# Start-up reordering in a fused attention and FFN block kernel: first-chunk transposes, staged weight splitting and folded-bias products interleaved with the first projections

A Trainium2 kernel in raw Bass, reviewed for correctness before it was run.

## The reference

~~~python
import numpy as np
import jax
import jax.numpy as jnp
def _softmax(x, axis=-1):
    return jax.nn.softmax(x, axis=axis)
def _gelu(x):
    return jax.nn.gelu(x, approximate=True)
def _silu(x):
    return jax.nn.silu(x)
def _sigmoid(x):
    return jax.nn.sigmoid(x)
def _layernorm(x, axis=-1, eps=1e-05):
    m = jnp.mean(x, axis=axis, keepdims=True)
    v = jnp.var(x, axis=axis, keepdims=True)
    return (x - m) / jnp.sqrt(v + eps)
def _scatter_add(tgt, idx, src, axis=0):
    return tgt.at[idx].add(src)
def _segment_sum(src, seg, n):
    return jax.ops.segment_sum(src, seg, n)
kernel_name = 'mk_seq_preln_d1_jaxref_r2_288565'
def setup_inputs(seed: int=0):
    np.random.seed(seed)
    _w = jnp.asarray
    def _L0_attn_setup():
        import jax, jax.numpy as jnp
        import numpy as np
        D_MODEL = 512
        N_HEADS = 16
        D_HEAD = D_MODEL // N_HEADS
        EPS = 1e-05
        def _forward(x, ln_g, ln_b, W_qkv, b_qkv, W_gate, b_gate, W_proj, b_proj):
            B, T, D = x.shape
            H, d = (N_HEADS, D_HEAD)
            mu = jnp.mean(x, axis=-1, keepdims=True)
            var = jnp.mean((x - mu) ** 2, axis=-1, keepdims=True)
            x_norm = (x - mu) * jax.lax.rsqrt(var + EPS) * ln_g + ln_b
            qkv = x_norm @ W_qkv + b_qkv
            q, k, v = jnp.split(qkv, 3, axis=-1)
            gate = jax.nn.sigmoid(x @ W_gate + b_gate)
            gate = gate / (jnp.mean(gate, axis=-1, keepdims=True) + EPS)
            q = (q * gate).reshape(B, T, H, d)
            k = (k * gate).reshape(B, T, H, d)
            v = v.reshape(B, T, H, d)
            q = jax.nn.relu(q.astype(jnp.float32)) ** 2 + EPS
            k = jax.nn.relu(k.astype(jnp.float32)) ** 2 + EPS
            v = v.astype(jnp.float32)
            qT = jnp.transpose(q, (1, 0, 2, 3))
            kT = jnp.transpose(k, (1, 0, 2, 3))
            vT = jnp.transpose(v, (1, 0, 2, 3))
            def step(carry, inp):
                kv_s, k_s = carry
                q_t, k_t, v_t = inp
                kv_s = kv_s + k_t[..., :, None] * v_t[..., None, :]
                k_s = k_s + k_t
                num = jnp.einsum('bhd,bhdm->bhm', q_t, kv_s)
                den = jnp.einsum('bhd,bhd->bh', q_t, k_s)[..., None] + EPS
                return ((kv_s, k_s), num / den)
            init = (jnp.zeros((B, H, d, d), jnp.float32), jnp.zeros((B, H, d), jnp.float32))
            _, outT = jax.lax.scan(step, init, (qT, kT, vT))
            out = jnp.transpose(outT, (1, 0, 2, 3)).astype(x.dtype).reshape(B, T, D)
            return out @ W_proj + b_proj
        key = jax.random.key(seed)
        ks = jax.random.split(key, 7)
        B, T = (4, 1024)
        s = 1.0 / np.sqrt(D_MODEL)
        return {'x': jax.random.normal(ks[0], (B, T, D_MODEL), dtype=jnp.float32), 'ln_g': jnp.ones((D_MODEL,), jnp.float32), 'ln_b': jnp.zeros((D_MODEL,), jnp.float32), 'W_qkv': jax.random.normal(ks[1], (D_MODEL, 3 * D_MODEL), jnp.float32) * s, 'b_qkv': jnp.zeros((3 * D_MODEL,), jnp.float32), 'W_gate': jax.random.normal(ks[2], (D_MODEL, D_MODEL), jnp.float32) * s, 'b_gate': jnp.zeros((D_MODEL,), jnp.float32), 'W_proj': jax.random.normal(ks[3], (D_MODEL, D_MODEL), jnp.float32) * s, 'b_proj': jnp.zeros((D_MODEL,), jnp.float32)}
    _L0_attn_in = _L0_attn_setup()
    def _L0_ffn_setup():
        import jax, jax.numpy as jnp
        import numpy as np
        D_MODEL, D_FF, RANK = (512, 2048, 128)
        B, S = (4, 2048)
        key = jax.random.key(seed)
        ks = jax.random.split(key, 7)
        return {'x': jax.random.normal(ks[0], (B, S, D_MODEL), dtype=jnp.float32), 'U1': jax.random.normal(ks[1], (D_MODEL, RANK), dtype=jnp.float32) * 0.02, 'V1': jax.random.normal(ks[2], (RANK, D_FF), dtype=jnp.float32) * 0.02, 'b1': jnp.zeros((D_FF,), dtype=jnp.float32), 'U2': jax.random.normal(ks[3], (D_FF, RANK), dtype=jnp.float32) * 0.02, 'V2': jax.random.normal(ks[4], (RANK, D_MODEL), dtype=jnp.float32) * 0.02, 'b2': jnp.zeros((D_MODEL,), dtype=jnp.float32)}
    _L0_ffn_in = _L0_ffn_setup()
    _d = {'L0_attn_x': _L0_attn_in['x'], 'L0_attn_ln_g': _L0_attn_in['ln_g'], 'L0_attn_ln_b': _L0_attn_in['ln_b'], 'L0_attn_W_qkv': _L0_attn_in['W_qkv'], 'L0_attn_b_qkv': _L0_attn_in['b_qkv'], 'L0_attn_W_gate': _L0_attn_in['W_gate'], 'L0_attn_b_gate': _L0_attn_in['b_gate'], 'L0_attn_W_proj': _L0_attn_in['W_proj'], 'L0_attn_b_proj': _L0_attn_in['b_proj'], 'L0_ffn_U1': _L0_ffn_in['U1'], 'L0_ffn_V1': _L0_ffn_in['V1'], 'L0_ffn_b1': _L0_ffn_in['b1'], 'L0_ffn_U2': _L0_ffn_in['U2'], 'L0_ffn_V2': _L0_ffn_in['V2'], 'L0_ffn_b2': _L0_ffn_in['b2']}
    _x0 = _d['L0_attn_x']
    _d['L0_attn_x'] = jax.random.normal(jax.random.fold_in(jax.random.key(seed), 1), (4, 2048, 512), dtype=_x0.dtype)
    del _x0
    return _d
def reference(L0_attn_x, L0_attn_ln_g, L0_attn_ln_b, L0_attn_W_qkv, L0_attn_b_qkv, L0_attn_W_gate, L0_attn_b_gate, L0_attn_W_proj, L0_attn_b_proj, L0_ffn_U1, L0_ffn_V1, L0_ffn_b1, L0_ffn_U2, L0_ffn_V2, L0_ffn_b2):
    def _L0_attn_ref(x, ln_g, ln_b, W_qkv, b_qkv, W_gate, b_gate, W_proj, b_proj):
        import jax, jax.numpy as jnp
        import numpy as np
        D_MODEL = 512
        N_HEADS = 16
        D_HEAD = D_MODEL // N_HEADS
        EPS = 1e-05
        def _forward(x, ln_g, ln_b, W_qkv, b_qkv, W_gate, b_gate, W_proj, b_proj):
            B, T, D = x.shape
            H, d = (N_HEADS, D_HEAD)
            mu = jnp.mean(x, axis=-1, keepdims=True)
            var = jnp.mean((x - mu) ** 2, axis=-1, keepdims=True)
            x_norm = (x - mu) * jax.lax.rsqrt(var + EPS) * ln_g + ln_b
            qkv = x_norm @ W_qkv + b_qkv
            q, k, v = jnp.split(qkv, 3, axis=-1)
            gate = jax.nn.sigmoid(x @ W_gate + b_gate)
            gate = gate / (jnp.mean(gate, axis=-1, keepdims=True) + EPS)
            q = (q * gate).reshape(B, T, H, d)
            k = (k * gate).reshape(B, T, H, d)
            v = v.reshape(B, T, H, d)
            q = jax.nn.relu(q.astype(jnp.float32)) ** 2 + EPS
            k = jax.nn.relu(k.astype(jnp.float32)) ** 2 + EPS
            v = v.astype(jnp.float32)
            qT = jnp.transpose(q, (1, 0, 2, 3))
            kT = jnp.transpose(k, (1, 0, 2, 3))
            vT = jnp.transpose(v, (1, 0, 2, 3))
            def step(carry, inp):
                kv_s, k_s = carry
                q_t, k_t, v_t = inp
                kv_s = kv_s + k_t[..., :, None] * v_t[..., None, :]
                k_s = k_s + k_t
                num = jnp.einsum('bhd,bhdm->bhm', q_t, kv_s)
                den = jnp.einsum('bhd,bhd->bh', q_t, k_s)[..., None] + EPS
                return ((kv_s, k_s), num / den)
            init = (jnp.zeros((B, H, d, d), jnp.float32), jnp.zeros((B, H, d), jnp.float32))
            _, outT = jax.lax.scan(step, init, (qT, kT, vT))
            out = jnp.transpose(outT, (1, 0, 2, 3)).astype(x.dtype).reshape(B, T, D)
            return out @ W_proj + b_proj
        return _forward(x, ln_g, ln_b, W_qkv, b_qkv, W_gate, b_gate, W_proj, b_proj)
    def _L0_ffn_ref(x, U1, V1, b1, U2, V2, b2):
        import jax, jax.numpy as jnp
        import numpy as np
        D_MODEL, D_FF, RANK = (512, 2048, 128)
        B, S = (4, 2048)
        P = jnp.einsum('bsd,dr->bsr', x, U1)
        H = jax.nn.gelu(jnp.einsum('bsr,rf->bsf', P, V1) + b1)
        Q = jnp.einsum('bsf,fr->bsr', H, U2)
        return jnp.einsum('bsr,rd->bsd', Q, V2) + b2
    x = L0_attn_x
    x = x + _L0_attn_ref(_layernorm(x, axis=-1), L0_attn_ln_g, L0_attn_ln_b, L0_attn_W_qkv, L0_attn_b_qkv, L0_attn_W_gate, L0_attn_b_gate, L0_attn_W_proj, L0_attn_b_proj)
    x = x + _L0_ffn_ref(_layernorm(x, axis=-1), L0_ffn_U1, L0_ffn_V1, L0_ffn_b1, L0_ffn_U2, L0_ffn_V2, L0_ffn_b2)
    return x
_drawn_inputs = setup_inputs
def setup_inputs(seed=0):
    import zlib
    import numpy as np
    out = dict(_drawn_inputs(seed))
    spreads = {'L0_attn_ln_g': (1.0, 0.2),
     'L0_attn_ln_b': (0.0, 0.1),
     'L0_attn_b_qkv': (0.0, 0.1),
     'L0_attn_b_gate': (0.0, 0.8),
     'L0_attn_b_proj': (0.0, 0.1),
     'L0_ffn_b1': (0.0, 0.8),
     'L0_ffn_b2': (0.0, 0.594)}
    factors = {'L0_ffn_U1': 5.451, 'L0_ffn_V1': 5.467, 'L0_ffn_U2': 3.935, 'L0_ffn_V2': 4.232}
    for name, (base, spread) in spreads.items():
        noise = np.random.default_rng([zlib.crc32(name.encode()), seed]).standard_normal(out[name].shape)
        drawn = base * np.exp(spread * noise) if base else spread * noise
        out[name] = jnp.asarray(drawn.astype(out[name].dtype))
    for name, factor in factors.items():
        out[name] = (out[name] * factor).astype(out[name].dtype)
    return out
~~~

## The kernel before

This version passed the check below.

Parts that the change does not touch are left out, as marked.

~~~python
import concourse.bass as bass
from concourse import mybir
from contextlib import ExitStack
F32 = mybir.dt.float32
F32R = mybir.dt.float32r
ALU = mybir.AluOpType
ACT = mybir.ActivationFunctionType
AX = mybir.AxisListType
P = 128
BATCHES = 4
SEQ = 2048
DM = 512
HEAD = 32
DFF = 2048
RANK = 128
KT = DM // P
HPG = P // HEAD
FT = DFF // P
PAIRS = FT // 2
CHUNKS = BATCHES * SEQ // P
POSITIONS = SEQ // P
GROUP = 2 * P
GROUPS = CHUNKS // 2
EPS = 1e-5
NH = DM // HEAD
# ... lines 26 to 61 left out
def block_kernel(nc, x, ln_g, ln_b, w_qkv, b_qkv, w_gate, b_gate, w_proj, b_proj,
                 u1, v1, b1, u2, v2, b2, out, carry_dram):
    ctx = ExitStack()
    with ctx:
        def sb(name, shape, dt=F32):
            return ctx.enter_context(nc.sbuf_tensor(name, shape, dt))
        def sb_over(name, over, shape, dt):
            with nc.sbuf_tensor(name, shape, F32) as first:
                pass
            return first, sb(over, shape, dt)
        def sem(name):
            return ctx.enter_context(nc.semaphore(name))
# ... lines 74 to 79 left out
        GATE, KEY, QUERY, VALUE = range(4)
# ... lines 81 to 86 left out
        causal = causal_r[:, :].bitcast(F32)
        ident = sb("ident", [P, P])
        minus_half, eps_col = sb("minus_half", [P, 1]), sb("eps_col", [P, 1])
        xs = sb("xs", [P, 4, DM])
# ... lines 91 to 106 left out
        den = sb("den", [P, 3, NH])
        zt_hi, zt_lo = sb("zt_hi", [P, KT, P], F32R), sb("zt_lo", [P, KT, P], F32R)
        key_t_hi, key_t_lo = sb("key_t_hi", [P, KT, P], F32R), sb("key_t_lo", [P, KT, P], F32R)
        ot_hi, ot_lo = key_t_hi, key_t_lo
        query_bd_hi = sb("query_bd_hi", [P, KT, HPG, P], F32R)
        query_bd_lo = sb("query_bd_lo", [P, KT, HPG, P], F32R)
        state_bd = sb("state_bd", [P, 4, KT, P])
        probs = sb("probs", [P, 2, HPG * P])
        x1t_hi, x1t_lo = sb("x1t_hi", [P, KT, GROUP], F32R), sb("x1t_lo", [P, KT, GROUP], F32R)
        pt_hi, pt_lo = sb("pt_hi", [P, GROUP], F32R), sb("pt_lo", [P, GROUP], F32R)
        qt_hi, qt_lo = pt_hi, pt_lo
        h_hi = sb("h_hi", [P, 2, 2 * GROUP], F32R)
        h_full, h_lo = sb_over("h_full", "h_lo", [P, 2, 2 * GROUP], F32R)
        lnb_wide = probs[:, 0, :].rearrange("p (k n) -> p k n", k=KT)
        def bank(name):
            return ctx.enter_context(nc.psum_tensor(name, [P, DM], F32))
        ps_a = bank("ps_a")
        ps_b = bank("ps_b")
        ps_t = bank("ps_t")
        ps_c = bank("ps_c")
        ps_d = bank("ps_d")
        ps_h = [bank("ps_h0"), bank("ps_h1")]
        ps_q = bank("ps_q")
        names = """vectors_turned cols_ready stage_hi stage_lo stage_bias bias_done consts_pool state_zero query_zero
            biases late_biases vectors wide bias_ready
            x_stats x_small z_ready xb_ready tz_done zt_hi_ready zt_ready
            gate_done gate_evac gate_sig gate_scale_ready
            key_done key_steps key_ready key_hi_ready key_lo_ready
            query_done query_steps query_ready value_done value_ready
            sums_done den_steps tk_done key_t_hi_ready key_t_ready tq_done query_t_ready
            query_bd_hi_ready query_bd_ready
            scores_done probs_ready state_done state_ready ot_done ot_hi_ready ot_ready
            y_done x1_steps x1_small z1_ready x1b_ready tx_done x1t_hi_ready x1t_ready
            p_done pt_hi_ready pt_ready h_done h_full_ready h_hi_ready h_lo_ready
            qacc_done qt_hi_ready qt_ready result_done result_ready carry_in""".split()
        s = {n: sem(n) for n in names}
        x_in = [sem(f"x_in{i}") for i in range(4)]
        stored = [sem(f"stored{i}") for i in range(4)]
        carry_out = [sem(f"carry_out{i}") for i in range(4)]
        stage_in = [sem(f"stage_in{i}") for i in range(6)]
        wq_v = w_qkv.rearrange("(k p) n -> k p n", p=P)
        wg_v = w_gate.rearrange("(k p) n -> k p n", p=P)
        tiles = [(wg_v[k, :, :], wx_hi[:, k, GATE, :], wx_lo[:, k, GATE, :], None, None) for k in range(KT)]
        for group, third in ((KEY, 1), (QUERY, 0), (VALUE, 2)):
            tiles += [(wq_v[k, :, third * DM:(third + 1) * DM], wx_hi[:, k, group, :],
                       wx_lo[:, k, group, :], k, group) for k in range(KT)]
        wp_v = w_proj.rearrange("(k p) n -> k p n", p=P)
        tiles += [(wp_v[k, :, :], wp_hi[:, k, :], wp_lo[:, k, :], None, None) for k in range(KT)]
        flat = "p k n -> p (k n)"
        tiles.append((u1.rearrange("(k p) n -> p k n", p=P), u1_hi[:, :, :].rearrange(flat),
                      u1_lo[:, :, :].rearrange(flat), None, None))
        for i in range(FT // 4):
            four = slice(4 * i, 4 * i + 4)
            tiles.append((v1[:, i * DM:(i + 1) * DM], v1_hi[:, four, :].rearrange(flat),
                          v1_lo[:, four, :].rearrange(flat), None, None))
        for i in range(FT // 4):
            four = slice(4 * i, 4 * i + 4)
            tiles.append((u2[i * DM:(i + 1) * DM, :].rearrange("(k p) n -> p k n", p=P),
                          u2_hi[:, four, :].rearrange(flat), u2_lo[:, four, :].rearrange(flat), None, None))
        tiles.append((v2, v2_hi[:, :], v2_lo[:, :], None, None))
        FIRST = 4 * KT
        early_tiles = [range(FIRST, FIRST + 3), range(FIRST + 7, FIRST + 9)]
        late_tiles = [range(FIRST + 3, FIRST + 7), range(FIRST + 9, len(tiles))]
        def stage(t):
            i = t % 6
            return x1s[:, i, :] if i < 4 else h_full[:, i - 4, :]
        with_bias = [t for t, tile in enumerate(tiles) if tile[4] is not None]
        bias_order = [KEY, QUERY, VALUE]
        block = ctx.enter_context(nc.Block())
        @block.sync
        def _(sp):
            def load_x(c):
                if not c.exists:
                    return
                wait(sp, s["x1_steps"], Chunk(c.p, c.off - 4).done(3, 1))
                sp.dma_start(xs[:, c.slot, :], x[c.slot, bass.ds(c.row, P), :]).then_inc(x_in[c.slot], 16)
            def store(c):
                sp.wait_ge(s["result_ready"], c.done())
                sp.dma_start(out[c.slot, bass.ds(c.row, P), :], x1s[:, c.slot, :]).then_inc(stored[c.slot], 16)
            at = 0
            for v, k in ((b1, FT), (ln_g, KT), (ln_b, KT)):
                sp.dma_start(vector_rows[at:at + k, :], v.rearrange("(k p) -> k p", p=P))\
                    .then_inc(s["vectors"], 16)
                at += k
            def load_tiles(ts):
                for t in ts:
                    src, slot = tiles[t][0], stage(t)
                    if t >= 6:
                        sp.wait_ge(s["stage_lo"], t - 5)
                        used = sum(w <= t - 6 for w in with_bias)
                        if used:
                            sp.wait_ge(s["stage_bias"], used)
                    dst = slot if len(src.shape) == 2 else slot.rearrange("p (k n) -> p k n", k=src.shape[1])
                    sp.dma_start(dst, src).then_inc(stage_in[t % 6], 16)
            load_x(Chunk(0, 0))
            load_tiles(range(8))
            load_x(Chunk(0, 1))
            load_tiles(range(8, FIRST))
            load_x(Chunk(0, 2))
            load_tiles(range(FIRST, FIRST + 6))
            def step(p, b):
                if isinstance(p, int) and 4 * p + b < 2:
                    load_tiles((range(FIRST + 6, FIRST + 9), range(FIRST + 9, len(tiles)))[b])
                if b % 2:
                    g = Group(p, (b - 5) // 2)
# ... lines 212 to 219 left out
                after = Chunk(p, b + 1)
                if after.exists and not after.first:
                    sp.wait_ge(carry_out[c.slot], c.dmas())
                    sp.dma_start(key_sums[:, :], carry_dram[after.slot:after.slot + 1, :].broadcast_to([P, DM]))\
# ... lines 224 to 230 left out
        def _(pool):
            E = nc.gpsimd
            E.memset(causal, 1.0).then_inc(s["consts_pool"], 1)
            E.memset(ident[:, :], 0.0).then_inc(s["consts_pool"], 1)
            E.memset(minus_half[:, :], -0.5).then_inc(s["consts_pool"], 1)
            E.memset(eps_col[:, :], EPS).then_inc(s["consts_pool"], 1)
            E.memset(probs[:, 0, :], 1.0).then_inc(s["consts_pool"], 1)
            pool.wait_ge(s["consts_pool"], 5)
            E.affine_select(out=causal_r[:, :], in_=causal, compare_op=ALU.is_ge, fill=0.0, base=0,
                            pattern=[[1, P]], channel_multiplier=-1).then_inc(s["consts_pool"], 1)
            E.affine_select(out=ident[:, :], in_=ident[:, :], compare_op=ALU.not_equal, fill=1.0, base=0,
                            pattern=[[-1, P]], channel_multiplier=1).then_inc(s["consts_pool"], 1)
            pool.wait_ge(s["cols_ready"], 1)
            for k in range(KT):
                E.tensor_scalar(lnb_wide[:, k, :], lnb_wide[:, k, :], lnb_cols[:, k:k + 1], 0.0,
                                ALU.mult, ALU.add).then_inc(s["wide"], 1)
            def tiny(out_, a, b, op, sem_):
                E.tensor_tensor(out_, a, b, op).then_inc(sem_, 1)
# ... lines 249 to 265 left out
            def add_bias(c):
                if c.exists:
                    pool.wait_ge(s["z_ready"], c.done())
                    E.tensor_tensor(xs[:, c.slot, :], xs[:, c.slot, :], bias_proj[:, :], ALU.add)\
                        .then_inc(s["xb_ready"], 1)
            pool.wait_ge(s["consts_pool"], 7)
            small_stats(Chunk(0, 0))
            small_stats(Chunk(0, 1))
            pool.wait_ge(s["late_biases"], 16 * 2)
            add_bias(Chunk(0, 0))
            def h_tail(g, i):
                pool.wait_ge(s["h_hi_ready"], g.done(PAIRS, i + 1))
                E.tensor_tensor(h_lo[:, i % 2, :], h_full[:, i % 2, :], h_hi[:, i % 2, :].bitcast(F32),
                                ALU.subtract).then_inc(s["h_lo_ready"], 1)
            def step(p, b):
                n, c, d = Chunk(p, b), Chunk(p, b - 1), Chunk(p, b - 2)
# ... lines 282 to 287 left out
                if c.exists:
                    if c.first:
                        pool.wait_ge(s["query_zero"], 2)
                    if d.exists:
                        pool.wait_ge(s["x1b_ready"], d.done())
# ... lines 293 to 296 left out
                    for j in range(HPG):
# ... lines 298 to 301 left out
                        E.tensor_tensor(query_bd_lo[rows, :, j, :], query_t[rows, :, :],
                                        query_bd_hi[rows, :, j, :].bitcast(F32), ALU.subtract)\
                            .then_inc(s["query_bd_ready"], 1)
                    pool.wait_ge(s["query_bd_ready"], c.done(HPG, HPG))
# ... lines 306 to 320 left out
                if n.exists:
                    pool.wait_ge(s["key_hi_ready"], n.done())
                    E.tensor_tensor(key_lo[:, :], keys[:, n.half, :], key_hi[:, :].bitcast(F32),
                                    ALU.subtract).then_inc(s["key_lo_ready"], 1)
                if ffn.exists:
                    h_tail(ffn, pairs[2])
                    h_tail(ffn, pairs[3])
                if c.exists:
                    pool.wait_ge(s["x1_steps"], c.done(3, 3))
                    wait(pool, s["z1_ready"], d.done())
                    tiny(small1[:, 0:1], moments1[:, 1:2], eps_col[:, :], ALU.add, s["x1_small"])
                    pool.wait_ge(s["x1_small"], c.done(2, 1))
                    tiny(small1[:, 1:2], small1[:, 0:1], minus_half[:, :], ALU.pow, s["x1_small"])
                small_stats(Chunk(p, b + 2))
            steps(pool, step)
        @block.scalar
        def _(act):
            E = nc.scalar
            act.dma_start(bias[:, GATE, :], b_gate.rearrange("(a n) -> a n", a=1).broadcast_to([P, DM]))\
                .then_inc(s["biases"], 16)
            act.wait_ge(s["vectors_turned"], 1)
            E.activation(cols[:, :], ps_q[:, 0:FT + 2 * KT], ACT.Copy).then_inc(s["cols_ready"], 1)
            act.wait_ge(s["cols_ready"], 1)
            def tile_heads(ts):
                for t in ts:
                    _, hi, _, k, _ = tiles[t]
                    act.wait_ge(stage_in[t % 6], 16 * (t // 6 + 1))
                    scale = 1.0 if k is None else g_cols[:, k:k + 1]
                    E.activation(hi, stage(t), ACT.Copy, scale=scale).then_inc(s["stage_hi"], 1)
            tile_heads(range(6))
            b_row = b_qkv.rearrange("(a n) -> a n", a=1)
            for group, third in ((KEY, 1), (QUERY, 0), (VALUE, 2)):
                act.dma_start(bias[:, group, :], b_row[:, third * DM:(third + 1) * DM].broadcast_to([P, DM]))\
                    .then_inc(s["biases"], 16)
            tile_heads(range(6, FIRST))
            act.dma_start(bias_proj[:, :], b_proj.rearrange("(a n) -> a n", a=1).broadcast_to([P, DM]))\
                .then_inc(s["late_biases"], 16)
            act.dma_start(bias_out[:, :], b2.rearrange("(a n) -> a n", a=1).broadcast_to([P, DM]))\
                .then_inc(s["late_biases"], 16)
            def z_head(c):
                if c.exists:
                    act.wait_ge(s["tz_done"], c.done())
                    E.activation(zt_hi[:, :, :].rearrange(flat), ps_t[:, :], ACT.Copy)\
                        .then_inc(s["zt_hi_ready"], 1)
            z_head(Chunk(0, 0))
            def gelu(g, i):
                act.wait_ge(s["h_done"], g.done(PAIRS, i + 1))
                for a in range(2):
                    last = E.activation(h_full[:, i % 2, a * GROUP:(a + 1) * GROUP],
                                        ps_h[i % 2][:, a * GROUP:(a + 1) * GROUP], ACT.Gelu_apprx_tanh,
                                        bias=b1_cols[:, 2 * i + a:2 * i + a + 1])
                last.then_inc(s["h_full_ready"], 1)
            def step(p, b):
                n, c, d = Chunk(p, b), Chunk(p, b - 1), Chunk(p, b - 2)
                ffn = Group(p, (b - 3) // 2) if b % 2 else Group(p, (b - 4) // 2)
                pairs = range(4) if b % 2 else range(4, 8)
                if isinstance(p, int) and 4 * p + b < 2:
                    tile_heads(early_tiles[b])
                if c.exists:
                    act.wait_ge(s["tq_done"], c.done())
                    E.activation(query_t.rearrange(flat), ps_t[:, :], ACT.Copy)\
                        .then_inc(s["query_t_ready"], 1)
                if n.exists:
                    act.wait_ge(s["gate_evac"], n.done())
                    E.activation(gate[:, :], gate[:, :], ACT.Sigmoid, accum_out=gate_sum[:, :])\
                        .then_inc(s["gate_sig"], 1)
                if d.exists:
                    act.wait_ge(s["tx_done"], d.done())
                    E.activation(x1t_hi[:, :, d.half * P:(d.half + 1) * P],
                                 ps_t[:, :].rearrange("p (k n) -> p k n", k=KT), ACT.Copy)\
                        .then_inc(s["x1t_hi_ready"], 1)
                if c.exists:
                    if c.first:
                        act.wait_ge(s["query_zero"], 2)
                    act.wait_ge(s["query_t_ready"], c.done())
                    for j in range(HPG):
                        rows = slice(HEAD * j, HEAD * (j + 1))
                        E.activation(query_bd_hi[rows, :, j, :], query_t[rows, :, :], ACT.Copy)\
                            .then_inc(s["query_bd_hi_ready"], 1)
                if c.exists:
                    act.wait_ge(s["tk_done"], c.done())
                    E.activation(key_t_hi[:, :, :].rearrange(flat), ps_t[:, :], ACT.Copy)\
                        .then_inc(s["key_t_hi_ready"], 1)
                if b % 2 and ffn.exists:
                    act.wait_ge(s["p_done"], ffn.done())
                    E.activation(pt_hi[:, :], ps_c[:, 0:GROUP], ACT.Copy).then_inc(s["pt_hi_ready"], 1)
                if ffn.exists and b % 2 == 0:
                    gelu(ffn, pairs[0])
# ... lines 409 to 412 left out
                if n.exists:
                    act.wait_ge(s["key_ready"], n.done())
                    if c.exists:
                        act.wait_ge(s["scores_done"], c.done(KT, 2))
                        act.wait_ge(s["query_bd_ready"], c.done(HPG, HPG))
                    E.activation(key_hi[:, :], keys[:, n.half, :], ACT.Copy).then_inc(s["key_hi_ready"], 1)
                if isinstance(p, int) and 4 * p + b < 2:
                    tile_heads(late_tiles[b])
                if ffn.exists:
                    gelu(ffn, pairs[2])
                if c.exists:
                    act.wait_ge(s["ot_done"], c.done())
                    E.activation(ot_hi[:, :, :].rearrange(flat), ps_b[:, :], ACT.Copy)\
                        .then_inc(s["ot_hi_ready"], 1)
                z_head(Chunk(p, b + 1))
                if ffn.exists:
                    gelu(ffn, pairs[3])
                    if b % 2 == 0:
                        act.wait_ge(s["qacc_done"], ffn.done())
                        E.activation(qt_hi[:, :], ps_q[:, 0:GROUP], ACT.Copy).then_inc(s["qt_hi_ready"], 1)
            steps(act, step)
        @block.vector
        def _(dve):
            E = nc.vector
# ... lines 437 to 446 left out
            def x_norm(c):
                if c.exists:
                    dve.wait_ge(s["x_small"], c.done(6, 2))
                    before = Chunk(c.p, c.off - 3)
                    if before.exists:
                        dve.wait_ge(s["tx_done"], before.done())
                    E.tensor_scalar(zs[:, :], xs[:, c.slot, :], moments[:, c.slot, 0:1], small[:, c.slot, 1:2],
                                    ALU.subtract, ALU.mult).then_inc(s["z_ready"], 1)
            for half in (query_bd_hi, query_bd_lo):
                E.memset(half[:, :, :, :].rearrange("p k j n -> p (k j n)").bitcast(F32), 0.0)\
                    .then_inc(s["query_zero"], 1)
            E.memset(state_bd[:, :, :, :].rearrange("p b k n -> p (b k n)"), 0.0).then_inc(s["state_zero"], 1)
            def first_stats(m):
                x_stats_wait(Chunk(0, m))
                x_stats(Chunk(0, m))
                dve.wait_ge(s["x_stats"], 2 * m + 1)
                x_moments(Chunk(0, m))
            first_stats(0)
            x_norm(Chunk(0, 0))
            dve.wait_ge(s["cols_ready"], 1)
            def tile_tails(ts):
                for t in ts:
                    _, hi, lo, k, _ = tiles[t]
                    dve.wait_ge(s["stage_hi"], t + 1)
                    if k is None:
                        E.tensor_tensor(lo, stage(t), hi.bitcast(F32), ALU.subtract)\
                            .then_inc(s["stage_lo"], 1)
                    else:
                        E.scalar_tensor_tensor(out=lo, in0=stage(t), scalar=g_cols[:, k:k + 1],
                                               in1=hi.bitcast(F32), op0=ALU.mult, op1=ALU.subtract)\
                            .then_inc(s["stage_lo"], 1)
            tile_tails(range(10))
            first_stats(1)
            tile_tails(range(10, FIRST))
            dve.wait_ge(s["biases"], 16 * 4)
            for i, group in enumerate(bias_order):
                dve.wait_ge(s["bias_done"], i + 1)
                ps = (ps_b, ps_c, ps_d)[i]
                E.tensor_tensor(bias[:, group, :], ps[:, :], bias[:, group, :], ALU.add)\
                    .then_inc(s["bias_ready"], 1)
            dve.wait_ge(s["bias_ready"], 3)
            def z_tail(c):
                if c.exists:
                    dve.wait_ge(s["zt_hi_ready"], c.done())
                    E.tensor_tensor(zt_lo[:, :, :].rearrange(flat), ps_t[:, :],
                                    zt_hi[:, :, :].rearrange(flat).bitcast(F32), ALU.subtract)\
                        .then_inc(s["zt_ready"], 1)
            z_tail(Chunk(0, 0))
            def squared_relu(n, done, chain, ps, group, dst, between=lambda: None):
                dve.wait_ge(done, n.done())
                E.scalar_tensor_tensor(out=dst, in0=ps[:, :], scalar=small[:, n.slot, 4:5],
                                       in1=bias[:, group, :], op0=ALU.mult, op1=ALU.add).then_inc(chain, 1)
                dve.wait_ge(chain, n.done(3, 1))
                E.scalar_tensor_tensor(out=dst, in0=dst, scalar=gate_scale[:, 1:2], in1=gate[:, :],
                                       op0=ALU.mult, op1=ALU.mult).then_inc(chain, 1)
                between()
                dve.wait_ge(chain, n.done(3, 2))
                E.scalar_tensor_tensor(out=dst, in0=dst, scalar=0.0, in1=dst, op0=ALU.max, op1=ALU.mult)\
                    .then_inc(chain, 1)
            def h_head(g, i):
                dve.wait_ge(s["h_full_ready"], g.done(PAIRS, i + 1))
                E.tensor_copy(h_hi[:, i % 2, :], h_full[:, i % 2, :]).then_inc(s["h_hi_ready"], 1)
            def step(p, b):
                n, c, d = Chunk(p, b), Chunk(p, b - 1), Chunk(p, b - 2)
                ffn = Group(p, (b - 3) // 2) if b % 2 else Group(p, (b - 4) // 2)
                pairs = range(4) if b % 2 else range(4, 8)
                def x1t_tail():
                    if d.exists:
                        dve.wait_ge(s["x1t_hi_ready"], d.done())
                        part = slice(d.half * P, (d.half + 1) * P)
                        E.tensor_tensor(x1t_lo[:, :, part], ps_t[:, :].rearrange("p (k n) -> p k n", k=KT),
                                        x1t_hi[:, :, part].bitcast(F32), ALU.subtract).then_inc(s["x1t_ready"], 1)
                if isinstance(p, int) and 4 * p + b < 2:
                    tile_tails(early_tiles[b])
                if n.exists:
                    dve.wait_ge(s["gate_done"], n.done())
                    E.tensor_tensor(gate[:, :], ps_b[:, :], bias[:, GATE, :], ALU.add)\
                        .then_inc(s["gate_evac"], 1)
                    dve.wait_ge(s["gate_sig"], n.done())
# ... lines 526 to 598 left out
                if n.exists:
# ... lines 600 to 603 left out
                    if n.first:
                        E.tensor_copy(key_sums[:, :], ps_b[:, :]).then_inc(den_steps, 1)
                    else:
                        dve.wait_ge(s["carry_in"], Chunk(n.p, n.off - 4).done(16, 16))
                        E.tensor_tensor(key_sums[:, :], ps_b[:, :], key_sums[:, :], ALU.add).then_inc(den_steps, 1)
                    dve.wait_ge(den_steps, n.done(6, 1))
                    dve.wait_ge(s["query_ready"], n.done())
# ... lines 611 to 641 left out
                if c.exists:
                    dve.wait_ge(s["x1_small"], c.done(2, 2))
                    after = Chunk(p, b + 1)
                    if after.exists:
                        dve.wait_ge(s["tz_done"], after.done())
                    elif d.exists:
                        dve.wait_ge(s["tx_done"], d.done())
                    E.tensor_scalar(zs[:, :], x1s[:, c.slot, :], moments1[:, 0:1], small1[:, 1:2],
                                    ALU.subtract, ALU.mult).then_inc(s["z1_ready"], 1)
                x_moments(ahead)
                if ffn.exists and b % 2 == 0:
                    dve.wait_ge(s["qt_hi_ready"], ffn.done())
                    E.tensor_tensor(qt_lo[:, :], ps_q[:, 0:GROUP], qt_hi[:, :].bitcast(F32), ALU.subtract)\
                        .then_inc(s["qt_ready"], 1)
            steps(dve, step)
        @block.tensor
        def _(pe):
            E = nc.tensor
            def product(ps, weights, moving, start=True, stop=True):
                last = len(weights) - 1
                for i, ((wh, wl), (mh, ml)) in enumerate(zip(weights, moving)):
                    E.matmul(ps, wh, mh, start=start and i == 0, stop=False)
                    E.matmul(ps, wh, ml, start=False, stop=False)
                    mm = E.matmul(ps, wl, mh, start=False, stop=stop and i == last)
                return mm
            def transpose4(src, done):
                for k in range(KT):
                    mm = E.transpose(ps_t[:, k * P:(k + 1) * P], src[:, k * P:(k + 1) * P], ident[:, :])
                mm.then_inc(done, 1)
            def project(group, ps, done):
                product(ps[:, :], [(zt_hi[:, k, :], zt_lo[:, k, :]) for k in range(KT)],
                        [(wx_hi[:, k, group, :], wx_lo[:, k, group, :]) for k in range(KT)]).then_inc(done, 1)
            pe.wait_ge(s["vectors"], 48)
            pe.wait_ge(s["consts_pool"], 7)
            rows = FT + 2 * KT
            E.transpose(ps_q[:, 0:rows], vector_rows, ident[0:rows, 0:rows]).then_inc(s["vectors_turned"], 1)
            pe.wait_ge(s["wide"], KT)
            for i, t in enumerate(with_bias):
                k, group = tiles[t][3], tiles[t][4]
                pe.wait_ge(stage_in[t % 6], 16 * (t // 6 + 1))
                ps = (ps_b, ps_c, ps_d)[bias_order.index(group)]
                mm = E.matmul(ps[:, :], lnb_wide[:, k, :], stage(t), start=k == 0, stop=k == KT - 1)
                mm.then_inc(s["stage_bias"], 1)
                if k == KT - 1:
                    pe.wait_ge(s["stage_bias"], i + 1)
                    E.transpose(ps_q[:, 0:P], ident[:, :], ident[:, :]).then_inc(s["bias_done"], 1)
            def tz(c):
                if not c.exists:
                    return
                pe.wait_ge(s["z_ready"], c.done())
                before = Chunk(c.p, c.off - 2)
                if before.exists:
                    pe.wait_ge(s["key_t_ready"], before.done())
                transpose4(zs, s["tz_done"])
            tz(Chunk(0, 0))
            def h_pair(g, i):
                if i == 0:
                    pe.wait_ge(s["pt_ready"], g.done())
                if i >= 2:
                    pe.wait_ge(s["h_full_ready"], g.done(PAIRS, i - 1))
                else:
                    wait(pe, s["h_full_ready"], Group(g.p, g.off - 1).done(PAIRS, PAIRS - 1 + i))
                for a in range(2):
                    j = 2 * i + a
                    mm = product(ps_h[i % 2][:, a * GROUP:(a + 1) * GROUP], [(v1_hi[:, j, :], v1_lo[:, j, :])],
                                 [(pt_hi[:, :], pt_lo[:, :])])
                mm.then_inc(s["h_done"], 1)
            def q_pair(g, i):
                pe.wait_ge(s["h_lo_ready"], g.done(PAIRS, i + 1))
                if i == 0:
                    wait(pe, s["qt_ready"], Group(g.p, g.off - 1).done())
                cols = [slice(a * GROUP, (a + 1) * GROUP) for a in range(2)]
                mm = product(ps_q[:, 0:GROUP], [(u2_hi[:, 2 * i + a, :], u2_lo[:, 2 * i + a, :]) for a in range(2)],
                             [(h_hi[:, i % 2, q], h_lo[:, i % 2, q]) for q in cols],
                             start=i == 0, stop=i == PAIRS - 1)
                if i == PAIRS - 1:
                    mm.then_inc(s["qacc_done"], 1)
            def step(p, b):
                n, c, d = Chunk(p, b), Chunk(p, b - 1), Chunk(p, b - 2)
                ffn = Group(p, (b - 3) // 2) if b % 2 else Group(p, (b - 4) // 2)
                result = Group(p, (b - 5) // 2) if b % 2 else None
                pairs = range(4) if b % 2 else range(4, 8)
                if n.exists:
                    pe.wait_ge(s["zt_ready"], n.done())
                    if c.exists:
                        pe.wait_ge(s["den_steps"], c.done(6, 1))
                    else:
                        pe.wait_ge(s["stage_lo"], FIRST)
                        pe.wait_ge(s["bias_ready"], 3)
                    project(GATE, ps_b, s["gate_done"])
                if c.exists:
                    pe.wait_ge(s["den_steps"], c.done(6, 6))
                    if n.exists:
                        pe.wait_ge(s["zt_ready"], n.done())
                    else:
                        pe.wait_ge(s["key_t_ready"], d.done())
                    transpose4(queries, s["tq_done"])
                if n.exists:
                    if d.exists:
                        pe.wait_ge(s["x1_steps"], d.done(3, 1))
                    project(KEY, ps_a, s["key_done"])
                if d.exists:
                    pe.wait_ge(s["z1_ready"], d.done())
                    if c.exists:
                        pe.wait_ge(s["query_t_ready"], c.done())
                    else:
                        pe.wait_ge(s["key_t_ready"], d.done())
                    transpose4(zs, s["tx_done"])
                if result is not None and result.exists:
                    pe.wait_ge(s["qt_ready"], result.done())
                    for a in range(2):
                        cols = slice(a * P, (a + 1) * P)
                        ps = (ps_d, ps_c)[a]
                        before = d if d.exists else Chunk(0, CHUNKS - 1)
                        if a == 0:
                            pe.wait_ge(s["probs_ready"], before.done(KT, KT))
                        else:
                            pe.wait_ge(s["state_ready"], before.done())
                        product(ps[:, :], [(qt_hi[:, cols], qt_lo[:, cols])], [(v2_hi[:, :], v2_lo[:, :])])\
                            .then_inc(s["result_done"], 1)
                if n.exists:
                    pe.wait_ge(s["gate_evac"], n.done())
                    project(QUERY, ps_b, s["query_done"])
                if c.exists:
                    if d.exists:
# ... lines 767 to 771 left out
                if b % 2 and ffn.exists:
                    if isinstance(p, int) and p == 0:
                        pe.wait_ge(s["stage_lo"], len(tiles))
                    pe.wait_ge(s["x1t_ready"], d.done())
                    pe.wait_ge(s["state_ready"], d.done())
                    if result.exists:
                        pe.wait_ge(s["result_ready"], result.chunk(1).done())
                    product(ps_c[:, 0:GROUP], [(u1_hi[:, k, :], u1_lo[:, k, :]) for k in range(KT)],
                            [(x1t_hi[:, k, :], x1t_lo[:, k, :]) for k in range(KT)]).then_inc(s["p_done"], 1)
                if ffn.exists and b % 2 == 0:
# ... lines 782 to 845 left out
                if c.exists:
# ... lines 847 to 849 left out
                    for ft in range(KT):
                        cols = slice(ft * P, (ft + 1) * P)
                        mm = E.matmul(ps_c[:, cols], keys[:, c.half, cols], values[:, c.half, cols],
                                      start=True, stop=True)
                    mm.then_inc(s["state_done"], 1)
                    mix(3).then_inc(s["ot_done"], 1)
                tz(Chunk(p, b + 1))
# ... lines 857 to 866 left out
                if c.exists:
                    if c.first:
                        pe.wait_ge(s["stage_lo"], FIRST + KT)
                    pe.wait_ge(s["ot_ready"], c.done())
                    if n.exists:
# ... lines 872 to 879 left out
_INS = ['L0_attn_x', 'L0_attn_ln_g', 'L0_attn_ln_b', 'L0_attn_W_qkv', 'L0_attn_b_qkv', 'L0_attn_W_gate',
        'L0_attn_b_gate', 'L0_attn_W_proj', 'L0_attn_b_proj', 'L0_ffn_U1', 'L0_ffn_V1', 'L0_ffn_b1',
        'L0_ffn_U2', 'L0_ffn_V2', 'L0_ffn_b2']
def kernel(**inputs):
# ... lines 884 to 889 left out
    for name in _INS:
        a = _np.ascontiguousarray(inputs[name])
        arrays[name] = a
        args.append(nc.dram_tensor(name, a.shape, _mybir.dt.from_np(a.dtype), kind="ExternalInput").ap())
    out = nc.dram_tensor("out", (BATCHES, SEQ, DM), _mybir.dt.float32, kind="ExternalOutput").ap()
    carry_dram = nc.dram_tensor("carry_rows", (BATCHES, DM), _mybir.dt.float32, kind="Internal").ap()
# ... lines 896 to 899 left out
~~~

## The change

The start-up phase is shortened by letting the first chunk's GATE and KEY projections begin as soon as their own weight tiles are split, instead of after all sixteen. The twelve `lnb_wide` bias matmuls move into the first step as `bias_products(0..2)`, placed around those projections. They accumulate in `bias_banks = [ps_c, ps_d, ps_h[0]]`, so `ps_a` and `ps_b` stay free for the projections. The first chunk's `z_head` and `z_tail` run after four tiles, and `stage_bias` replaces `bias_done` and its dummy transposes.

~~~diff
--- before.py
+++ after.py
@@ -126,9 +126,9 @@
         ps_c = bank("ps_c")
         ps_d = bank("ps_d")
         ps_h = [bank("ps_h0"), bank("ps_h1")]
         ps_q = bank("ps_q")
-        names = """vectors_turned cols_ready stage_hi stage_lo stage_bias bias_done consts_pool state_zero query_zero
+        names = """vectors_turned cols_ready stage_hi stage_lo stage_bias consts_pool state_zero query_zero
             biases late_biases vectors wide bias_ready
             x_stats x_small z_ready xb_ready tz_done zt_hi_ready zt_ready
             gate_done gate_evac gate_sig gate_scale_ready
             key_done key_steps key_ready key_hi_ready key_lo_ready
@@ -171,8 +171,9 @@
             i = t % 6
             return x1s[:, i, :] if i < 4 else h_full[:, i - 4, :]
         with_bias = [t for t, tile in enumerate(tiles) if tile[4] is not None]
         bias_order = [KEY, QUERY, VALUE]
+        bias_banks = [ps_c, ps_d, ps_h[0]]
         block = ctx.enter_context(nc.Block())
         @block.sync
         def _(sp):
             def load_x(c):
@@ -340,15 +341,22 @@
                 .then_inc(s["biases"], 16)
             act.wait_ge(s["vectors_turned"], 1)
             E.activation(cols[:, :], ps_q[:, 0:FT + 2 * KT], ACT.Copy).then_inc(s["cols_ready"], 1)
             act.wait_ge(s["cols_ready"], 1)
+            def z_head(c):
+                if c.exists:
+                    act.wait_ge(s["tz_done"], c.done())
+                    E.activation(zt_hi[:, :, :].rearrange(flat), ps_t[:, :], ACT.Copy)\
+                        .then_inc(s["zt_hi_ready"], 1)
             def tile_heads(ts):
                 for t in ts:
                     _, hi, _, k, _ = tiles[t]
                     act.wait_ge(stage_in[t % 6], 16 * (t // 6 + 1))
                     scale = 1.0 if k is None else g_cols[:, k:k + 1]
                     E.activation(hi, stage(t), ACT.Copy, scale=scale).then_inc(s["stage_hi"], 1)
-            tile_heads(range(6))
+            tile_heads(range(KT))
+            z_head(Chunk(0, 0))
+            tile_heads(range(KT, 6))
             b_row = b_qkv.rearrange("(a n) -> a n", a=1)
             for group, third in ((KEY, 1), (QUERY, 0), (VALUE, 2)):
                 act.dma_start(bias[:, group, :], b_row[:, third * DM:(third + 1) * DM].broadcast_to([P, DM]))\
                     .then_inc(s["biases"], 16)
@@ -356,14 +364,8 @@
             act.dma_start(bias_proj[:, :], b_proj.rearrange("(a n) -> a n", a=1).broadcast_to([P, DM]))\
                 .then_inc(s["late_biases"], 16)
             act.dma_start(bias_out[:, :], b2.rearrange("(a n) -> a n", a=1).broadcast_to([P, DM]))\
                 .then_inc(s["late_biases"], 16)
-            def z_head(c):
-                if c.exists:
-                    act.wait_ge(s["tz_done"], c.done())
-                    E.activation(zt_hi[:, :, :].rearrange(flat), ps_t[:, :], ACT.Copy)\
-                        .then_inc(s["zt_hi_ready"], 1)
-            z_head(Chunk(0, 0))
             def gelu(g, i):
                 act.wait_ge(s["h_done"], g.done(PAIRS, i + 1))
                 for a in range(2):
                     last = E.activation(h_full[:, i % 2, a * GROUP:(a + 1) * GROUP],
@@ -463,8 +465,14 @@
                 x_moments(Chunk(0, m))
             first_stats(0)
             x_norm(Chunk(0, 0))
             dve.wait_ge(s["cols_ready"], 1)
+            def z_tail(c):
+                if c.exists:
+                    dve.wait_ge(s["zt_hi_ready"], c.done())
+                    E.tensor_tensor(zt_lo[:, :, :].rearrange(flat), ps_t[:, :],
+                                    zt_hi[:, :, :].rearrange(flat).bitcast(F32), ALU.subtract)\
+                        .then_inc(s["zt_ready"], 1)
             def tile_tails(ts):
                 for t in ts:
                     _, hi, lo, k, _ = tiles[t]
                     dve.wait_ge(s["stage_hi"], t + 1)
@@ -474,25 +482,20 @@
                     else:
                         E.scalar_tensor_tensor(out=lo, in0=stage(t), scalar=g_cols[:, k:k + 1],
                                                in1=hi.bitcast(F32), op0=ALU.mult, op1=ALU.subtract)\
                             .then_inc(s["stage_lo"], 1)
-            tile_tails(range(10))
+            tile_tails(range(KT))
+            z_tail(Chunk(0, 0))
+            tile_tails(range(KT, 10))
             first_stats(1)
             tile_tails(range(10, FIRST))
             dve.wait_ge(s["biases"], 16 * 4)
             for i, group in enumerate(bias_order):
-                dve.wait_ge(s["bias_done"], i + 1)
-                ps = (ps_b, ps_c, ps_d)[i]
+                dve.wait_ge(s["stage_bias"], KT * (i + 1))
+                ps = bias_banks[i]
                 E.tensor_tensor(bias[:, group, :], ps[:, :], bias[:, group, :], ALU.add)\
                     .then_inc(s["bias_ready"], 1)
             dve.wait_ge(s["bias_ready"], 3)
-            def z_tail(c):
-                if c.exists:
-                    dve.wait_ge(s["zt_hi_ready"], c.done())
-                    E.tensor_tensor(zt_lo[:, :, :].rearrange(flat), ps_t[:, :],
-                                    zt_hi[:, :, :].rearrange(flat).bitcast(F32), ALU.subtract)\
-                        .then_inc(s["zt_ready"], 1)
-            z_tail(Chunk(0, 0))
             def squared_relu(n, done, chain, ps, group, dst, between=lambda: None):
                 dve.wait_ge(done, n.done())
                 E.scalar_tensor_tensor(out=dst, in0=ps[:, :], scalar=small[:, n.slot, 4:5],
                                        in1=bias[:, group, :], op0=ALU.mult, op1=ALU.add).then_inc(chain, 1)
@@ -674,18 +677,16 @@
             pe.wait_ge(s["vectors"], 48)
             pe.wait_ge(s["consts_pool"], 7)
             rows = FT + 2 * KT
             E.transpose(ps_q[:, 0:rows], vector_rows, ident[0:rows, 0:rows]).then_inc(s["vectors_turned"], 1)
-            pe.wait_ge(s["wide"], KT)
-            for i, t in enumerate(with_bias):
-                k, group = tiles[t][3], tiles[t][4]
-                pe.wait_ge(stage_in[t % 6], 16 * (t // 6 + 1))
-                ps = (ps_b, ps_c, ps_d)[bias_order.index(group)]
-                mm = E.matmul(ps[:, :], lnb_wide[:, k, :], stage(t), start=k == 0, stop=k == KT - 1)
-                mm.then_inc(s["stage_bias"], 1)
-                if k == KT - 1:
-                    pe.wait_ge(s["stage_bias"], i + 1)
-                    E.transpose(ps_q[:, 0:P], ident[:, :], ident[:, :]).then_inc(s["bias_done"], 1)
+            def bias_products(i):
+                if i == 0:
+                    pe.wait_ge(s["wide"], KT)
+                for t in with_bias[KT * i:KT * (i + 1)]:
+                    k = tiles[t][3]
+                    pe.wait_ge(stage_in[t % 6], 16 * (t // 6 + 1))
+                    E.matmul(bias_banks[i][:, :], lnb_wide[:, k, :], stage(t), start=k == 0, stop=k == KT - 1)\
+                        .then_inc(s["stage_bias"], 1)
             def tz(c):
                 if not c.exists:
                     return
                 pe.wait_ge(s["z_ready"], c.done())
@@ -725,11 +726,14 @@
                     pe.wait_ge(s["zt_ready"], n.done())
                     if c.exists:
                         pe.wait_ge(s["den_steps"], c.done(6, 1))
                     else:
-                        pe.wait_ge(s["stage_lo"], FIRST)
-                        pe.wait_ge(s["bias_ready"], 3)
+                        bias_products(0)
+                        pe.wait_ge(s["stage_lo"], KT)
                     project(GATE, ps_b, s["gate_done"])
+                    if not c.exists:
+                        bias_products(1)
+                        pe.wait_ge(s["stage_lo"], 2 * KT)
                 if c.exists:
                     pe.wait_ge(s["den_steps"], c.done(6, 6))
                     if n.exists:
                         pe.wait_ge(s["zt_ready"], n.done())
@@ -739,8 +743,11 @@
                 if n.exists:
                     if d.exists:
                         pe.wait_ge(s["x1_steps"], d.done(3, 1))
                     project(KEY, ps_a, s["key_done"])
+                    if not c.exists:
+                        bias_products(2)
+                        pe.wait_ge(s["stage_lo"], FIRST)
                 if d.exists:
                     pe.wait_ge(s["z1_ready"], d.done())
                     if c.exists:
                         pe.wait_ge(s["query_t_ready"], c.done())
~~~

## The check

The check is the build for the chip, then a run in the instruction-level simulator with its race detector on. The run must end, and the outputs must be finite and agree with the reference within bounds. The ways it can end:

A. it passes
B. a data race: two accesses to the same memory (SBUF, PSUM or DRAM) that nothing orders, a PSUM bank conflict among them
C. a semaphore race: a wait that different increments can meet, or an increment or clear that is not ordered with a wait and can change what the wait sees
D. deadlock or hang: instructions wait on each other for ever, whether the build finds the cycle, the simulator stops, or the run times out
E. NaN or inf turns up in an output or on the way
F. wrong values: finite, but they differ from the reference by more than the check allows
G. a read of memory that was never written or still holds another tile's data, or an access out of bounds
H. the build refuses the kernel: no space, an operand or instruction that the hardware rules do not allow, or a check of the builder such as low-precision accumulation
I. the chip stops the program with an error

## The review, before the run

**Bias banks, the largest risk.** PE formerly waited on `bias_ready` 3 before any projection, and that wait is gone. PE now writes `ps_c`, `ps_d` and `ps_h[0]`, and DVE reads each after `dve.wait_ge(s["stage_bias"], KT * (i + 1))`.
- Each of the twelve matmuls increments once, so 4, 8 and 12 mean that one, two and three groups are complete.
- Until QUERY, PE writes only GATE to `ps_b` and KEY to `ps_a`, and neither is a bias bank.
- QUERY follows `pe.wait_ge(s["gate_evac"], n.done())`. DVE produces `gate_evac` only after its own `dve.wait_ge(s["bias_ready"], 3)`.
- Every later PE write to the three banks is therefore ordered after the bias reads. This transitive edge deserves the least trust, but it holds.

**Staging slots.** Reloading tile t waits for `stage_lo >= t - 5` and for the bias matmuls of all tiles up to t-6.
- t=10 needs `stage_lo` 5 and `stage_bias` 1; t=13 needs 8 and 4; t=15 needs 10 and 6; t=16 needs 11 and 7; t=21 needs 16 and 12.
- No slot is overwritten before its head, tail and bias product have finished.
- `stage_in[t % 6]` never has two loads in flight.

**Deadlock trace.**
- `tz` needs only `z_ready`, which DVE gives before any tail.
- ACT heads 0–3 and `z_head`, then DVE tails 0–3 and `z_tail`, give `zt_ready` 1.
- `bias_products(0)` reads tiles 4–7. Tiles 6 and 7 need only `stage_lo` 1 and 2.
- GATE needs `stage_lo` 4.
- `bias_products(1)` reads tiles 8–11. Tiles 10 and 11 need `stage_bias` 1 and 2, already given, and `stage_lo` 5 and 6 from tails 4 and 5.
- KEY needs `stage_lo` 8, within `tile_tails(range(KT, 10))`.
- `bias_products(2)` reads tiles 12–15, which need `stage_bias` 3–6; eight increments exist by then.
- DVE's wait for 12 needs nothing that DVE does afterwards. PE's wait for `stage_lo` FIRST comes from tails finished before DVE's bias loop.
- DVE's step-0 tails 16–18 need `stage_bias` 7–9 and `stage_lo` 11–13, all available. PE then gets `gate_evac`. No cycle appears.
- Pool's `late_biases` wait follows `small_stats` for chunks 0 and 1, so it does not hold back `z_ready`.

**Weights against projections.** `stage_lo` 4 covers GATE tiles 0–3, 8 covers KEY tiles 4–7, and FIRST covers QUERY and VALUE. DVE waits on `stage_hi` for each tile, so `stage_lo` also orders ACT's high parts.

**`ps_t`, `zs`, `zt_hi`, `zt_lo`.** PE waits for `zt_ready` 1 in step 0 before the next transpose into `ps_t`. DVE's later write of `zs` follows `zt_hi_ready`, hence `tz_done`. Safe.

**`lnb_wide` lives in `probs[:, 0, :]`.** Its last read is in `bias_products(2)`. DVE waits for `stage_bias` 12 before step 0, and scores first exist in step 1. Safe.

**`ps_q`.** The dummy transposes are gone. ACT's read of `ps_q` into `cols` precedes later PE writes through `cols_ready`, Pool and `wide`. Safe.

**Accumulation flags.** Per the Trainium skill's PSUM page, a starting matmul clears written-bits over its whole bank on the 32-partition quadrants it writes. Each bias group has its own bank and closes before that bank is reused, with `start=k == 0`. Reuse of `ps_h[0]` starts through `product` with `start` set. Safe.

**Indexing.** `with_bias` is KEY 4–7, QUERY 8–11, VALUE 12–15, matching `bias_order`. The operands are the same unscaled staged weights as before, so values are unchanged.

**Guards and names.** `if not c.exists` sits under `n.exists`, so these blocks run only for chunk 0. Both shown uses of `bias_done` are removed, and `z_head` and `z_tail` are defined before use.

Chances: A 92%, B 3%, C 1%, D 2%, E 0.3%, F 0.7%, G 0.5%, H 0.4%, I 0.1%.

Forecast: A

## The result

The version passed the check.

## Which parts matter

Each of these was run through the same check:

- the change without its part at lines 729 to 743 (from `pe.wait_ge(s["stage_lo"], FIRST)`) of the kernel before: deadlocked ("DeadlockException: Deadlock detected! / simulate(): machine quiescent with 17 timeline(s) still parked — deadlock: /   core 0 I-1331: parked on SemWait { wait: SyncWait { sync_type: semaphore, id: 187, ant_name: Some("stage_in4"), wait_mode: sem_ge_imm, wait_value: Some(32), wait_reg: None }, receive_overhead_ns: 8 }")

## Why

The pass rests on three things: early products that free the staging slots, banks that the first projections do not touch, and an indirect edge that protects those banks later.

**Staging loop.** From tile 10 on, SP reloads a slot only after `sp.wait_ge(s["stage_bias"], used)`. For tile 10, `used` counts bias tiles up to 4, so it is 1. The order of PE's code supplies these increments:
- `bias_products(0)` stands before the GATE wait and gives 4, which covers tiles up to 13.
- `bias_products(1)` follows GATE and gives 8. Tiles 14 and 15 need only 5 and 6, and tiles 16 and 17 need 7 and 8.
- `bias_products(2)` follows KEY and gives 12.

PE's own waits are graded to match: `KT` before GATE, `2 * KT` before KEY, and `FIRST` only after all twelve products.

**What the left-out run shows.** Without the part at lines 729 to 743, PE keeps its old waits before GATE, and `bias_products` is defined but never called. In code order:
- SP stands in `load_tiles(range(8, FIRST))`, before tile 10.
- ACT stands in `tile_heads(range(6, FIRST))`, at tile 10.
- DVE stands in `tile_tails(range(10, FIRST))`.
- PE stands before GATE in step 0, on `stage_lo` 16.

SP waits for `stage_bias` 1, which no remaining instruction increments. ACT waits for SP's load, DVE for ACT's head part, and PE for DVE's tail. The printed wait fits: tile 10 uses `stage_in[4]`, and `16 * (10 // 6 + 1)` is 32. With `bias_products` uncalled, ACT's head loop is the only place shown that makes this wait.

Two smaller slips would hang too by the same counts (not run). Keeping `pe.wait_ge(s["stage_lo"], FIRST)` before GATE, with only `bias_products(0)` ahead of it, leaves `stage_bias` at 4 while tile 14 needs 5. Keeping the `bias_ready` 3 wait there stops DVE at the tail of tile 14 for the same reason, and its bias loop after that would need 12.

**Bank choice.** The earlier code put the KEY bias in `ps_b`. GATE now writes `ps_b` before DVE has evacuated any bias: DVE's bias loop follows the tails of tiles 14 and 15, whose reloads need products that PE issues after GATE. The line `bias_banks = [ps_c, ps_d, ps_h[0]]` removes the clash, since GATE uses `ps_b` and KEY uses `ps_a`. Keeping `ps_b` for the KEY bias would have let GATE overwrite it before DVE read it, which by that order means wrong values (not run).

**Later use of the bias banks.** DVE reads each bank after `dve.wait_ge(s["stage_bias"], KT * (i + 1))`. It passes `dve.wait_ge(s["bias_ready"], 3)` before step 0, where it issues `gate_evac`. PE waits for `gate_evac` before QUERY, so every PE write after that point follows the bias reads.

**First chunk's transposes.** `z_head` and `z_tail` had to move forward on ACT and DVE, because PE asks for `zt_ready` before it calls `bias_products(0)`. Left after all sixteen tiles, they would sit behind tile 10, which needs a bias product that PE has not issued. That would be a hang (not run).

**What stays open.** Besides the kernel before, only the whole change and one removal were run. The bank choice and the moved transposes are closed by reading and by the clean pass, not by separate runs. Some lines of the steps are left out above.

## On a chip

The pass shows one modelled interleaving with no race reported; whether start-up is really shorter on a chip is shown by nothing above. The Trainium skill's PSUM page says that overlapping accesses by two engines to one bank and quadrant raise an error on the chip, so the bias banks depend there on the same `stage_bias` and `gate_evac` edges, which rest on the code.

## The review in hindsight

The forecast was right. Two steps decided it. One was counting `stage_bias` against each reload, with "t=10 needs `stage_lo` 5 and `stage_bias` 1". The other was noticing that PE's removed `bias_ready` wait survives through `gate_evac`.

The left-out run supports the first count. With no products issued, the run stops on `stage_in4` at 32, which is the load of tile 10, the second use of its slot.

The deadlock trace was somewhat short at the front. It says "`tz` needs only `z_ready`", which is true of PE's own wait, but the chain behind `z_ready` was barely followed. It runs back through Pool's statistics, `wide`, `cols_ready` and `vectors_turned`; PE issues the transpose for `vectors_turned` before `tz`, so it is safe as far as the shown lines go.

The review also did not say why `z_head` and `z_tail` had to move together with the products. It only traced that the new order works.

## What to carry to other kernels

When work that frees a ring of staging buffers moves to a later place in an engine's program, count for each reload how many increments it needs, and check that the engine issues them before any of its own waits that depend on that reload. A wait for all the tiles must not stand ahead of releases that reloads of those tiles need; splitting it into graded waits is one way to avoid that. When an early wait that protected a PSUM bank is removed, check which later semaphore, if any, now carries the same order, and choose banks that nothing else writes before that point.
